# A change to a kernel

A Trainium2 kernel in Tile for eight cores. Each change is traced through the code before it is run; then its result is given, and at the end why.

## The inputs

From the reference program:

~~~python
kernel_name = 'mk_conv_seq_d1_conv_nchw512_r2_c1aab3'
_drawn_inputs = setup_float32
def setup_float32(seed: int=0):
    np.random.seed(seed)
    _w = jnp.asarray
    def _rec_inputs():
        import jax
        import jax.numpy as jnp
        _gk = jax.random.key(0)
        x = 7.22e-05 + 1 * jax.random.normal(jax.random.fold_in(_gk, 1), (4, 256, 32, 32), jnp.float32)
        return x
    x = _rec_inputs()
    def _L0_conv_setup():
        import jax, jax.numpy as jnp
        import numpy as np
        C = 256
        CQK = C // 8
        key = jax.random.key(0)
        ks = jax.random.split(key, 7)
        s = 0.02
        x = jax.random.normal(ks[0], (4, C, 32, 32), dtype=jnp.float32)
        Wq = jax.random.normal(ks[1], (CQK, C), dtype=jnp.float32) * s
        bq = jnp.zeros((CQK,), dtype=jnp.float32)
        Wk = jax.random.normal(ks[2], (CQK, C), dtype=jnp.float32) * s
        bk = jnp.zeros((CQK,), dtype=jnp.float32)
        Wv = jax.random.normal(ks[3], (C, C), dtype=jnp.float32) * s
        bv = jnp.zeros((C,), dtype=jnp.float32)
        return {'x': x, 'Wq': Wq, 'bq': bq, 'Wk': Wk, 'bk': bk, 'Wv': Wv, 'bv': bv}
    _L0_conv_all = _L0_conv_setup()
    _L0_conv_in = {k: v for k, v in _L0_conv_all.items() if k in ('Wq', 'bq', 'Wk', 'bk', 'Wv', 'bv')}
    del _L0_conv_all
    return {'x': x, 'L0_conv_Wq': _L0_conv_in['Wq'], 'L0_conv_bq': _L0_conv_in['bq'], 'L0_conv_Wk': _L0_conv_in['Wk'], 'L0_conv_bk': _L0_conv_in['bk'], 'L0_conv_Wv': _L0_conv_in['Wv'], 'L0_conv_bv': _L0_conv_in['bv']}
def setup_float32(seed=0):
    import zlib
    import numpy as np
    out = dict(_drawn_inputs(seed))
    spreads = {'L0_conv_bq': (0.0, 0.8), 'L0_conv_bk': (0.0, 0.8), 'L0_conv_bv': (0.0, 0.1)}
    factors = {'L0_conv_Wq': 4.268, 'L0_conv_Wk': 4.042, 'L0_conv_Wv': 3.241}
    for name, (base, spread) in spreads.items():
        noise = np.random.default_rng([zlib.crc32(name.encode()), seed]).standard_normal(out[name].shape)
        drawn = base * np.exp(spread * noise) if base else spread * noise
        out[name] = jnp.asarray(drawn.astype(out[name].dtype))
    for name, factor in factors.items():
        out[name] = (out[name] * factor).astype(out[name].dtype)
    return out
def setup_inputs():
    return {k: jnp.asarray(v).astype(jnp.bfloat16) for k, v in setup_float32(0).items()}
~~~

## The kernel

This version passes the check below.

~~~python
import concourse.bass as bass
from concourse import mybir
from concourse.libnrt import (
    PhysicalAddress,
    get_dma_mask_from_physical,
    logical_to_physical_core_id,
)
from concourse.masks import make_identity
P = 128
BF = mybir.dt.bfloat16
F32 = mybir.dt.float32
ACT = mybir.ActivationFunctionType
ALU = mybir.AluOpType
AX = mybir.AxisListType
ENG = mybir.EngineType
NT = 4
VW = 130
def input_shard_spec():
    return {
        "x": (("core_b", "core_a"), None, None, None),
        "L0_conv_Wv": ("hbm", None),
    }
def kernel(tc, ins, outs):
    nc = tc.nc
    x = ins["x"].rearrange("b (k p) h w -> p (b k) (h w)", p=P)
    out = outs[0].rearrange("b (k p) h w -> p (b k) (h w)", p=P).rearrange(
        "p a (t j) -> p a t j", t=NT
    )
    wq, wk, wv = ins["L0_conv_Wq"], ins["L0_conv_Wk"], ins["L0_conv_Wv"]
    bq, bk, bv = ins["L0_conv_bq"], ins["L0_conv_bk"], ins["L0_conv_bv"]
    def place(arm):
        rank = arm.logical % 8
        base = arm.logical - rank
        phys = [
            logical_to_physical_core_id(base + r, arm.node_id_4, trn_type="TRN2")
            for r in range(8)
        ]
        return rank, phys
    def batch(rank):
        core_a, core_b = rank // 4, rank // 2 % 2
        return core_b * 2 + core_a
    with (
        tc.sbuf_pool(name="sb", bufs=1) as sb,
        tc.sbuf_pool(name="wk", bufs=2) as wkp,
        tc.psum_pool(name="ps", bufs=1) as psp,
    ):
        x_sb = sb.tile([P, 2, 1024], BF, name="x_sb")
        wq_sb = sb.tile([32, 256], BF, name="wq_sb")
        wk_sb = sb.tile([32, 256], BF, name="wk_sb")
        wv_sb = sb.tile([P, 256], BF, name="wv_sb")
        bq_sb = sb.tile([P, 1], BF, name="bq_sb")
        bk_sb = sb.tile([P, 1], BF, name="bk_sb")
        bv_sb = sb.tile([P, 2], BF, name="bv_sb")
        bv32 = sb.tile([P, 2], F32, name="bv32")
        xb = sb.tile([P, 2, NT, P], F32, name="xb")
        full = [sb.tile([P, 4, 2, 2, P], BF, name=f"full{i}") for i in range(NT)]
        ident = sb.tile([P, P], BF, name="ident")
        warm = sb.tile([P, 512], BF, name="warm")
        negid = sb.tile([P, P], BF, name="negid")
        wkT = sb.tile([P, 2, P], BF, name="wkT")
        wqT = sb.tile([P, 2, P], BF, name="wqT")
        wvT = sb.tile([P, 2, P], BF, name="wvT")
        vT = sb.tile([P, 2, 8, VW], BF, name="vT")
        ka = sb.tile([P, 1024], BF, name="ka")
        qd = sb.tile([P, NT, P], BF, name="qd")
        junk = sb.tile([P, 512], BF, name="junk")
        with tc.collective(
            replica_groups=[list(range(8))],
            shared_outs=[vT[:], *(t[:] for t in full)],
            sems=NT * 2 + 1,
        ) as cc:
            vsem = cc.sems[NT * 2]
            with tc.manual_schedule(
                engines={ENG.PE, ENG.Activation, ENG.DVE, ENG.SP, ENG.Pool}
            ):
                nc.sync.dma_start(out=wk_sb[:], in_=wk[:, :])
                nc.scalar.dma_start(out=x_sb[:, :, 0:512], in_=x[:, :, 0:512])
                nc.sync.dma_start(out=wq_sb[:], in_=wq[:, :])
                nc.scalar.dma_start(out=x_sb[:, :, 512:1024], in_=x[:, :, 512:1024])
                nc.sync.dma_start(out=wv_sb[:], in_=wv[:, :])
                nc.sync.dma_start(out=bk_sb[96:128, :], in_=bk[:].unsqueeze(1))
                nc.sync.dma_start(out=bq_sb[96:128, :], in_=bq[:].unsqueeze(1))
                nc.vector.memset(warm[:], 0.0)
                nc.vector.memset(qd[0:96], 0.0)
                hp = nc.tensor.partition_id() % 2
                tab = wkp.tile([P, 1], F32, name="tab")
                nc.scalar.activation(tab[:], warm[:, 0:1], ACT.Exp)
                make_identity(nc, ident[:])
                nc.gpsimd.memset(ka[0:96], -1.0)
                nc.gpsimd.tensor_scalar(negid[:], ident[:], -1.0, None, op0=ALU.mult)
                nc.gpsimd.dma_start(out=bv_sb[:], in_=bv[:].rearrange("(k p) -> p k", p=P))
                hg = nc.gpsimd.partition_id() % 2
                nc.gpsimd.memset(vT[:, 0, :, P:VW], 1.0)
                nc.gpsimd.tensor_copy(bv32[:], bv_sb[:])
                x_t = x_sb[:].rearrange("p k (t h i) -> p k t h i", t=NT, h=2)
                def residual(f, ch):
                    k = hg if ch == 0 else 1 - hg
                    nc.gpsimd.tensor_scalar(
                        xb[:, ch, 2 * f : 2 * f + 2, :],
                        x_t[:, bass.ds(k, 1), 2 * f : 2 * f + 2, bass.ds(hg, 1), :],
                        bv32[:, bass.ds(k, 1)],
                        None,
                        op0=ALU.add,
                    )
                def bank(i, shape, name, dt=F32):
                    return psp.tile(shape, dt, name=name, offset=2048 * i)
                pwm = bank(4, [P, 512], "pwm")
                def warm_up(cols):
                    nc.tensor.matmul(
                        pwm[:, 0:cols], warm[:, 0:P], warm[:, 0:cols], start=True, stop=True
                    )
                warm_up(512)
                pw = {}
                def w_trans(w, b, src):
                    pw[w] = bank(b, [P, 2, 32], f"pw{w}", BF)
                    for kc in range(2):
                        nc.tensor.transpose(
                            pw[w][:, kc, :], src[:, kc * P : (kc + 1) * P], ident[0:32, 0:32]
                        )
                def w_evac(copy, w, dst):
                    copy(
                        dst[:].rearrange("p k (g d) -> p k g d", g=4),
                        pw[w][:].unsqueeze(2).to_broadcast([P, 2, 4, 32]),
                    )
                pk = {}
                pq = {}
                def k_mm(i, b, lo, n):
                    pk[i] = bank(b, [P, n], f"pk{i}")
                    for kc in range(2):
                        nc.tensor.matmul(
                            pk[i][:],
                            wkT[:, kc, :],
                            x_sb[:, kc, lo : lo + n],
                            start=kc == 0,
                            stop=kc == 1,
                        )
                def q_mm(it, b, n):
                    pq[it] = bank(b, [P, n, P], f"pq{it}")
                    for kc in range(2):
                        nc.tensor.matmul(
                            pq[it][:],
                            wqT[:, kc, :],
                            x_t[:, kc, it : it + n, bass.ds(hp, 1), :],
                            start=kc == 0,
                            stop=kc == 1,
                        )
                def add_bias(eng, dst, src, b):
                    if eng is nc.vector:
                        nc.vector.tensor_scalar(dst, src, b[96:128, :], None, op0=ALU.add)
                    else:
                        nc.scalar.activation(dst, src, ACT.Identity, bias=b[96:128, :])
                def k_evac(eng, i, lo, n):
                    add_bias(eng, ka[96:128, lo : lo + n], pk[i][96:128], bk_sb)
                def q_evac(eng, it, n):
                    add_bias(eng, qd[96:128, it : it + n, :], pq[it][96:128], bq_sb)
                def s1_half(it, h):
                    if isinstance(s1[it], list):
                        return s1[it][h][:]
                    return s1[it][:, h * 512 : (h + 1) * 512]
                def s1_mm(it, h):
                    nc.tensor.matmul(
                        s1_half(it, h),
                        qd[:, it, :],
                        ka[:, h * 512 : (h + 1) * 512],
                        start=True,
                        stop=True,
                    )
                def v_proj(c):
                    pv = bank((7, 3)[c], [P, 4, P], f"pv{c}")
                    for j in range(4):
                        jt = c * 4 + j
                        for kc in range(2):
                            nc.tensor.matmul(
                                pv[:, j, :],
                                x_sb[:, kc, jt * P : (jt + 1) * P],
                                wvT[:, kc, :],
                                start=kc == 0,
                                stop=kc == 1,
                            )
                    return pv
                def v_evac(c, pv):
                    nc.scalar.copy(vT[:, 0, c * 4 : (c + 1) * 4, 0:P], pv[:])
                row_max, nm = {}, {}
                s1, s2, e, acc, rec = {}, {}, {}, {}, {}
                def max_part(it, h):
                    src = s1_half(it, h)
                    if h == 0:
                        row_max[it] = wkp.tile([P, 1], F32, name="mh")
                        nm[it] = wkp.tile([P, 1], F32 if it else BF, name="mf" if it else "m")
                        nc.vector.reduce_max(row_max[it][:], src, axis=AX.X)
                    else:
                        nc.vector.tensor_scalar(
                            junk[:],
                            src,
                            row_max[it][:],
                            None,
                            op0=ALU.max,
                            op1=ALU.max,
                            accum_out=nm[it][:],
                        )
                def full_max(it):
                    nm[it] = wkp.tile([P, 1], F32, name="mf")
                    nc.vector.reduce_max(nm[it][:], s1[it][:], axis=AX.X)
                def make_diag(eng, it):
                    for lo, hi in ((0, 96), (96, 128)):
                        eng.tensor_scalar(
                            qd[0 : hi - lo, it, lo:hi],
                            ident[lo:hi, lo:hi],
                            nm[it][lo:hi, :],
                            None,
                            op0=ALU.mult,
                        )
                def sT_mm(it, b, halves=(0, 1)):
                    if 0 in halves:
                        s2[it] = [bank(b + h, [P, 4, P], f"s2_{it}_{h}") for h in range(2)]
                    for h in halves:
                        for j in range(4):
                            jt = h * 4 + j
                            nc.tensor.matmul(
                                s2[it][h][:, j, :],
                                ka[:, jt * P : (jt + 1) * P],
                                qd[:, it, :],
                                start=it > 0 or j == 0,
                                stop=it > 0,
                            )
                def sub_max(it, h):
                    nc.tensor.matmul(
                        s2[it][h][:],
                        nm[it][:, 0:1].to_broadcast([P, P]),
                        negid[:].unsqueeze(1).to_broadcast([P, 4, P]),
                        start=False,
                        stop=True,
                    )
                def exp(it, h):
                    if h == 0:
                        e[it] = wkp.tile([P, 8, P], BF, name="e")
                    nc.scalar.activation(e[it][:, h * 4 : (h + 1) * 4, :], s2[it][h][:], ACT.Exp)
                def av(it, ch, lo, hi):
                    if lo == 0 and ch == 0:
                        acc[it] = [
                            bank((0, 6, 0, 2)[it] + c, [P, 512], f"acc{it}_{c}") for c in range(2)
                        ]
                    n = P + 1 - ch
                    for jt in range(lo, hi):
                        nc.tensor.matmul(
                            acc[it][ch][:, 0:n],
                            e[it][:, jt, :],
                            vT[:, ch, jt, 0:n],
                            start=jt == 0,
                            stop=jt == 7,
                        )
                def recip(it):
                    rec[it] = wkp.tile([P, 1], F32, name="r")
                    nc.vector.reciprocal(rec[it][:], acc[it][0][:, P : P + 1])
                o = {}
                def scale(it, ch):
                    o[it, ch] = wkp.tile([P, P], BF, name=f"o{ch}")
                    nc.scalar.activation(
                        o[it, ch][:], acc[it][ch][:, 0:P], ACT.Copy, scale=rec[it][:]
                    )
                def pT(it, ch):
                    return acc[it][ch][:, 256:320].bitcast(BF)
                def out_t(it, ch):
                    nc.tensor.transpose(pT(it, ch), o[it, ch][:], ident[:])
                def finish(it, ch):
                    nc.vector.tensor_tensor(
                        full[it][:, 0, ch, 0, :], pT(it, ch), xb[:, ch, it, :], op=ALU.add
                    )
                def scale_v(it, ch):
                    o[it, ch] = wkp.tile([P, P], BF, name=f"o{ch}")
                    nc.vector.tensor_scalar(
                        o[it, ch][:], acc[it][ch][:, 0:P], rec[it][:], None, op0=ALU.mult
                    )
                w_trans("k", 5, wk_sb)
                w_evac(nc.vector.tensor_copy, "k", wkT)
                warm_up(512)
                warm_up(512)
                w_trans("q", 6, wq_sb)
                w_evac(nc.scalar.copy, "q", wqT)
                k_mm(0, 0, 0, 256)
                k_evac(nc.scalar, 0, 0, 256)
                k_mm(1, 1, 256, 256)
                k_evac(nc.scalar, 1, 256, 256)
                q_mm(0, 5, 1)
                q_evac(nc.vector, 0, 1)
                k_mm(2, 2, 512, 256)
                k_evac(nc.scalar, 2, 512, 256)
                pwv = bank(7, [P, 2, P], "pwv", BF)
                for kc in range(2):
                    nc.tensor.transpose(
                        pwv[:, kc, :], wv_sb[:, kc * P : (kc + 1) * P], ident[:]
                    )
                nc.vector.tensor_copy(wvT[:], pwv[:])
                k_mm(3, 3, 768, 256)
                k_evac(nc.scalar, 3, 768, 256)
                s1[0] = [bank(4 + h, [P, 512], f"s1_0_{h}") for h in range(2)]
                s1_mm(0, 0)
                max_part(0, 0)
                q_mm(1, 6, 1)
                q_evac(nc.scalar, 1, 1)
                pv0 = v_proj(0)
                v_evac(0, pv0)
                s1_mm(0, 1)
                max_part(0, 1)
                pv1 = v_proj(1)
                v_evac(1, pv1)
                q_mm(2, 2, 2)
                q_evac(nc.scalar, 2, 2)
                s1[1] = bank(0, [P, 1024], "s1_1")
                s1_mm(1, 0)
                s1_mm(1, 1)
                residual(0, 0)
                residual(0, 1)
                residual(1, 0)
                for arm in tc.SwitchCoreId([ENG.Pool], n=256):
                    rank, phys = place(arm)
                    peer = rank ^ 1
                    pa = PhysicalAddress.from_phys(phys[peer])
                    mask = get_dma_mask_from_physical(phys[rank], phys[peer])
                    cc.remote_dma(
                        vT[:, 1].rearrange("p j c -> p (j c)"),
                        vT[:, 0].rearrange("p j c -> p (j c)"),
                        remote_sem=vsem,
                        pid=pa.pnc,
                        routing_id=pa.rid,
                        dma_engine_mask=mask,
                    )
                    cc.wait_inc(vsem, bin(mask).count("1"), acquire=[vT[:, 1]])
                for h in range(2):
                    sT_mm(0, 6, (h,))
                    sub_max(0, h)
                    exp(0, h)
                s1[2] = bank(2, [P, 1024], "s1_2")
                s1_mm(2, 0)
                s1_mm(2, 1)
                full_max(1)
                make_diag(nc.gpsimd, 1)
                residual(1, 1)
                av(0, 0, 0, 4)
                s1[3] = [bank(4 + h, [P, 512], f"s1_3_{h}") for h in range(2)]
                s1_mm(3, 0)
                full_max(2)
                av(0, 0, 4, 8)
                recip(0)
                make_diag(nc.vector, 2)
                av(0, 1, 0, 8)
                scale(0, 0)
                scale(0, 1)
                max_part(3, 0)
                sT_mm(1, 6)
                exp(1, 0)
                exp(1, 1)
                s1_mm(3, 1)
                out_t(0, 0)
                finish(0, 0)
                out_t(0, 1)
                finish(0, 1)
                max_part(3, 1)
                sT_mm(2, 2)
                exp(2, 0)
                exp(2, 1)
                av(1, 0, 0, 8)
                recip(1)
                make_diag(nc.vector, 3)
                av(1, 1, 0, 8)
                scale(1, 0)
                scale(1, 1)
                av(2, 0, 0, 4)
                sT_mm(3, 4, (0,))
                exp(3, 0)
                out_t(1, 0)
                finish(1, 0)
                sT_mm(3, 4, (1,))
                exp(3, 1)
                out_t(1, 1)
                finish(1, 1)
                av(2, 0, 4, 8)
                recip(2)
                scale_v(2, 0)
                av(2, 1, 0, 8)
                scale_v(2, 1)
                out_t(2, 0)
                finish(2, 0)
                av(3, 0, 0, 4)
                out_t(2, 1)
                finish(2, 1)
                av(3, 1, 0, 4)
                av(3, 0, 4, 8)
                recip(3)
                scale_v(3, 0)
                av(3, 1, 4, 8)
                scale(3, 1)
                out_t(3, 0)
                finish(3, 0)
                out_t(3, 1)
                finish(3, 1)
            for arm in tc.SwitchCoreId([ENG.Pool, ENG.SP], n=256):
                rank, phys = place(arm)
                masks = [get_dma_mask_from_physical(phys[r], phys[0]) for r in range(1, 8)]
                if rank == 0:
                    for it in range(NT):
                        for g in range(2):
                            src = full[it][:, 2 * g : 2 * g + 2]
                            n_in = sum(
                                2 * bin(masks[r - 1]).count("1")
                                for r in range(1, 8)
                                if batch(r) // 2 == g
                            )
                            cc.wait_inc(cc.sems[it * 2 + g], n_in, acquire=[src])
                            nc.sync.dma_start(
                                out=out[:, 4 * g : 4 * g + 4, it],
                                in_=src.rearrange("p b k h i -> p (b k) (h i)"),
                            )
                else:
                    pa = PhysicalAddress.from_phys(phys[0])
                    b, h = batch(rank), rank % 2
                    for it in range(NT):
                        for ch in range(2):
                            cc.remote_dma(
                                full[it][:, b, ch ^ h, h, :],
                                full[it][:, 0, ch, 0, :],
                                remote_sem=cc.sems[it * 2 + b // 2],
                                pid=pa.pnc,
                                routing_id=pa.rid,
                                dma_engine_mask=masks[rank - 1],
                            )
~~~

## The check

Each version is built for the chip and then run in the instruction-level simulator with its race detector on. The run must end, and the outputs must be finite and agree with the reference within bounds. A version can fail by a data race, a semaphore race, a deadlock, NaN or inf, wrong values, a read of memory that it has not written, or a refusal by the build. The simulator fills memory that was never written with NaN and refuses most reads of bytes that still belong to an earlier tile. Tile gives a tile its slot at its first write; tiles of one tag take their slots in the order in which the code first writes them, while other ready work may be reordered; a deadlock over slots is found when the kernel is built.

## Change 1, to the kernel above

~~~diff
--- before.py
+++ after.py
@@ -61,6 +61,8 @@
         wqT = sb.tile([P, 2, P], BF, name="wqT")
         wvT = sb.tile([P, 2, P], BF, name="wvT")
         vT = sb.tile([P, 2, 8, VW], BF, name="vT")
+        kk = sb.tile([P, 1024], BF, name="kk")
+        qq = sb.tile([P, NT, P], BF, name="qq")
         ka = sb.tile([P, 1024], BF, name="ka")
         qd = sb.tile([P, NT, P], BF, name="qd")
         junk = sb.tile([P, 512], BF, name="junk")
@@ -73,23 +75,27 @@
             with tc.manual_schedule(
                 engines={ENG.PE, ENG.Activation, ENG.DVE, ENG.SP, ENG.Pool}
             ):
+                def four(b):
+                    return b[:].unsqueeze(0).to_broadcast([4, 32])
                 nc.sync.dma_start(out=wk_sb[:], in_=wk[:, :])
-                nc.scalar.dma_start(out=x_sb[:, :, 0:512], in_=x[:, :, 0:512])
-                nc.sync.dma_start(out=wq_sb[:], in_=wq[:, :])
-                nc.scalar.dma_start(out=x_sb[:, :, 512:1024], in_=x[:, :, 512:1024])
-                nc.sync.dma_start(out=wv_sb[:], in_=wv[:, :])
-                nc.sync.dma_start(out=bk_sb[96:128, :], in_=bk[:].unsqueeze(1))
-                nc.sync.dma_start(out=bq_sb[96:128, :], in_=bq[:].unsqueeze(1))
+                nc.scalar.dma_start(out=x_sb[:, :, 0:256], in_=x[:, :, 0:256])
+                nc.sync.dma_start(out=x_sb[:, :, 256:512], in_=x[:, :, 256:512])
+                nc.scalar.dma_start(out=wq_sb[:], in_=wq[:, :])
+                nc.sync.dma_start(out=x_sb[:, :, 512:768], in_=x[:, :, 512:768])
+                nc.scalar.dma_start(out=wv_sb[:], in_=wv[:, :])
+                nc.sync.dma_start(out=x_sb[:, :, 768:1024], in_=x[:, :, 768:1024])
                 nc.vector.memset(warm[:], 0.0)
                 nc.vector.memset(qd[0:96], 0.0)
                 hp = nc.tensor.partition_id() % 2
                 tab = wkp.tile([P, 1], F32, name="tab")
                 nc.scalar.activation(tab[:], warm[:, 0:1], ACT.Exp)
+                nc.gpsimd.dma_start(out=bk_sb[:], in_=four(bk))
                 make_identity(nc, ident[:])
-                nc.gpsimd.memset(ka[0:96], -1.0)
-                nc.gpsimd.tensor_scalar(negid[:], ident[:], -1.0, None, op0=ALU.mult)
+                nc.gpsimd.dma_start(out=bq_sb[:], in_=four(bq))
+                nc.gpsimd.tensor_scalar(negid[:], ident[:], -0.25, None, op0=ALU.mult)
                 nc.gpsimd.dma_start(out=bv_sb[:], in_=bv[:].rearrange("(k p) -> p k", p=P))
                 hg = nc.gpsimd.partition_id() % 2
+                nc.gpsimd.memset(ka[0:96], -1.0)
                 nc.gpsimd.memset(vT[:, 0, :, P:VW], 1.0)
                 nc.gpsimd.tensor_copy(bv32[:], bv_sb[:])
                 x_t = x_sb[:].rearrange("p k (t h i) -> p k t h i", t=NT, h=2)
@@ -110,6 +116,7 @@
                         pwm[:, 0:cols], warm[:, 0:P], warm[:, 0:cols], start=True, stop=True
                     )
                 warm_up(512)
+                warm_up(256)
                 pw = {}
                 def w_trans(w, b, src):
                     pw[w] = bank(b, [P, 2, 32], f"pw{w}", BF)
@@ -146,40 +153,41 @@
                         )
                 def add_bias(eng, dst, src, b):
                     if eng is nc.vector:
-                        nc.vector.tensor_scalar(dst, src, b[96:128, :], None, op0=ALU.add)
+                        nc.vector.tensor_scalar(dst, src, b[:], None, op0=ALU.add)
                     else:
-                        nc.scalar.activation(dst, src, ACT.Identity, bias=b[96:128, :])
+                        nc.scalar.activation(dst, src, ACT.Identity, bias=b[:])
                 def k_evac(eng, i, lo, n):
-                    add_bias(eng, ka[96:128, lo : lo + n], pk[i][96:128], bk_sb)
+                    add_bias(eng, kk[:, lo : lo + n], pk[i][:], bk_sb)
                 def q_evac(eng, it, n):
-                    add_bias(eng, qd[96:128, it : it + n, :], pq[it][96:128], bq_sb)
+                    add_bias(eng, qq[:, it : it + n, :], pq[it][:], bq_sb)
                 def s1_half(it, h):
                     if isinstance(s1[it], list):
                         return s1[it][h][:]
                     return s1[it][:, h * 512 : (h + 1) * 512]
-                def s1_mm(it, h):
+                def s1_mm(it, h, rows=slice(0, P)):
                     nc.tensor.matmul(
                         s1_half(it, h),
-                        qd[:, it, :],
-                        ka[:, h * 512 : (h + 1) * 512],
+                        qq[rows, it, :],
+                        kk[rows, h * 512 : (h + 1) * 512],
                         start=True,
                         stop=True,
                     )
-                def v_proj(c):
-                    pv = bank((7, 3)[c], [P, 4, P], f"pv{c}")
-                    for j in range(4):
+                pv = {}
+                def v_proj(c, lo=0, hi=4):
+                    if lo == 0:
+                        pv[c] = bank((2, 3)[c], [P, 4, P], f"pv{c}")
+                    for j in range(lo, hi):
                         jt = c * 4 + j
                         for kc in range(2):
                             nc.tensor.matmul(
-                                pv[:, j, :],
+                                pv[c][:, j, :],
                                 x_sb[:, kc, jt * P : (jt + 1) * P],
                                 wvT[:, kc, :],
                                 start=kc == 0,
                                 stop=kc == 1,
                             )
-                    return pv
-                def v_evac(c, pv):
-                    nc.scalar.copy(vT[:, 0, c * 4 : (c + 1) * 4, 0:P], pv[:])
+                def v_evac(c):
+                    nc.scalar.copy(vT[:, 0, c * 4 : (c + 1) * 4, 0:P], pv[c][:])
                 row_max, nm = {}, {}
                 s1, s2, e, acc, rec = {}, {}, {}, {}, {}
                 def max_part(it, h):
@@ -211,7 +219,7 @@
                             op0=ALU.mult,
                         )
                 def sT_mm(it, b, halves=(0, 1)):
-                    if 0 in halves:
+                    if it not in s2:
                         s2[it] = [bank(b + h, [P, 4, P], f"s2_{it}_{h}") for h in range(2)]
                     for h in halves:
                         for j in range(4):
@@ -220,8 +228,25 @@
                                 s2[it][h][:, j, :],
                                 ka[:, jt * P : (jt + 1) * P],
                                 qd[:, it, :],
-                                start=it > 0 or j == 0,
-                                stop=it > 0,
+                                start=True,
+                                stop=True,
+                            )
+                def group(g):
+                    return slice(32 * g, 32 * g + 32)
+                def s1_and_sT():
+                    s1[1] = bank(0, [P, 1024], "s1_1")
+                    s2[0] = [bank(6 + h, [P, 4, P], f"s2_0_{h}") for h in range(2)]
+                    for h in range(2):
+                        s1_mm(1, h, group(h))
+                    for j in range(4):
+                        for h in range(2):
+                            jt = h * 4 + j
+                            nc.tensor.matmul(
+                                s2[0][h][:, j, :],
+                                kk[group(2 + h), jt * P : (jt + 1) * P],
+                                qq[group(2 + h), 0, :],
+                                start=j == 0,
+                                stop=False,
                             )
                 def sub_max(it, h):
                     nc.tensor.matmul(
@@ -236,7 +261,7 @@
                         e[it] = wkp.tile([P, 8, P], BF, name="e")
                     nc.scalar.activation(e[it][:, h * 4 : (h + 1) * 4, :], s2[it][h][:], ACT.Exp)
                 def av(it, ch, lo, hi):
-                    if lo == 0 and ch == 0:
+                    if it not in acc:
                         acc[it] = [
                             bank((0, 6, 0, 2)[it] + c, [P, 512], f"acc{it}_{c}") for c in range(2)
                         ]
@@ -274,44 +299,51 @@
                 w_trans("k", 5, wk_sb)
                 w_evac(nc.vector.tensor_copy, "k", wkT)
                 warm_up(512)
-                warm_up(512)
-                w_trans("q", 6, wq_sb)
-                w_evac(nc.scalar.copy, "q", wqT)
                 k_mm(0, 0, 0, 256)
                 k_evac(nc.scalar, 0, 0, 256)
+                w_trans("q", 6, wq_sb)
+                w_evac(nc.vector.tensor_copy, "q", wqT)
                 k_mm(1, 1, 256, 256)
                 k_evac(nc.scalar, 1, 256, 256)
                 q_mm(0, 5, 1)
                 q_evac(nc.vector, 0, 1)
                 k_mm(2, 2, 512, 256)
                 k_evac(nc.scalar, 2, 512, 256)
+                k_mm(3, 3, 768, 256)
+                k_evac(nc.scalar, 3, 768, 256)
                 pwv = bank(7, [P, 2, P], "pwv", BF)
                 for kc in range(2):
                     nc.tensor.transpose(
                         pwv[:, kc, :], wv_sb[:, kc * P : (kc + 1) * P], ident[:]
                     )
                 nc.vector.tensor_copy(wvT[:], pwv[:])
-                k_mm(3, 3, 768, 256)
-                k_evac(nc.scalar, 3, 768, 256)
                 s1[0] = [bank(4 + h, [P, 512], f"s1_0_{h}") for h in range(2)]
                 s1_mm(0, 0)
                 max_part(0, 0)
                 q_mm(1, 6, 1)
                 q_evac(nc.scalar, 1, 1)
-                pv0 = v_proj(0)
-                v_evac(0, pv0)
+                v_proj(0, 0, 2)
                 s1_mm(0, 1)
                 max_part(0, 1)
-                pv1 = v_proj(1)
-                v_evac(1, pv1)
+                v_proj(0, 2, 4)
+                v_evac(0)
+                s1_and_sT()
                 q_mm(2, 2, 2)
                 q_evac(nc.scalar, 2, 2)
-                s1[1] = bank(0, [P, 1024], "s1_1")
-                s1_mm(1, 0)
-                s1_mm(1, 1)
+                v_proj(1)
+                v_evac(1)
+                for h in range(2):
+                    sub_max(0, h)
+                    exp(0, h)
+                s1[2] = [bank(2 + h, [P, 512], f"s1_2_{h}") for h in range(2)]
+                s1[3] = [bank(4 + h, [P, 512], f"s1_3_{h}") for h in range(2)]
+                for g, (it, h) in enumerate(((2, 0), (2, 1), (3, 0), (3, 1))):
+                    s1_mm(it, h, group(g))
+                for f in range(2):
+                    nc.gpsimd.tensor_copy(
+                        ka[96:128, f * 512 : (f + 1) * 512], kk[96:128, f * 512 : (f + 1) * 512]
+                    )
                 residual(0, 0)
-                residual(0, 1)
-                residual(1, 0)
                 for arm in tc.SwitchCoreId([ENG.Pool], n=256):
                     rank, phys = place(arm)
                     peer = rank ^ 1
@@ -326,73 +358,71 @@
                         dma_engine_mask=mask,
                     )
                     cc.wait_inc(vsem, bin(mask).count("1"), acquire=[vT[:, 1]])
-                for h in range(2):
-                    sT_mm(0, 6, (h,))
-                    sub_max(0, h)
-                    exp(0, h)
-                s1[2] = bank(2, [P, 1024], "s1_2")
-                s1_mm(2, 0)
-                s1_mm(2, 1)
+                nc.gpsimd.tensor_copy(qd[96:128, 1:NT, :], qq[96:128, 1:NT, :])
+                residual(0, 1)
                 full_max(1)
-                make_diag(nc.gpsimd, 1)
+                make_diag(nc.vector, 1)
+                sT_mm(1, 6, (0,))
+                max_part(2, 0)
+                av(0, 0, 0, 4)
+                exp(1, 0)
+                sT_mm(1, 6, (1,))
+                max_part(2, 1)
+                av(0, 0, 4, 8)
+                max_part(3, 0)
+                exp(1, 1)
+                av(1, 0, 0, 4)
+                av(0, 1, 0, 8)
+                av(1, 0, 4, 8)
+                make_diag(nc.gpsimd, 2)
+                residual(1, 0)
                 residual(1, 1)
-                av(0, 0, 0, 4)
-                s1[3] = [bank(4 + h, [P, 512], f"s1_3_{h}") for h in range(2)]
-                s1_mm(3, 0)
-                full_max(2)
-                av(0, 0, 4, 8)
                 recip(0)
-                make_diag(nc.vector, 2)
-                av(0, 1, 0, 8)
+                av(1, 1, 0, 4)
+                max_part(3, 1)
                 scale(0, 0)
                 scale(0, 1)
-                max_part(3, 0)
-                sT_mm(1, 6)
-                exp(1, 0)
-                exp(1, 1)
-                s1_mm(3, 1)
+                sT_mm(2, 2, (0,))
+                recip(1)
+                scale(1, 0)
+                out_t(0, 1)
+                make_diag(nc.vector, 3)
                 out_t(0, 0)
+                finish(0, 1)
+                av(1, 1, 4, 8)
+                sT_mm(2, 2, (1,))
+                exp(2, 0)
+                out_t(1, 0)
+                sT_mm(3, 4, (0,))
                 finish(0, 0)
-                out_t(0, 1)
-                finish(0, 1)
-                max_part(3, 1)
-                sT_mm(2, 2)
-                exp(2, 0)
                 exp(2, 1)
-                av(1, 0, 0, 8)
-                recip(1)
-                make_diag(nc.vector, 3)
-                av(1, 1, 0, 8)
-                scale(1, 0)
-                scale(1, 1)
+                scale_v(1, 1)
+                exp(3, 0)
                 av(2, 0, 0, 4)
-                sT_mm(3, 4, (0,))
-                exp(3, 0)
-                out_t(1, 0)
+                out_t(1, 1)
+                sT_mm(3, 4, (1,))
+                av(2, 0, 4, 8)
                 finish(1, 0)
-                sT_mm(3, 4, (1,))
+                av(2, 1, 0, 4)
+                finish(1, 1)
+                recip(2)
+                av(2, 1, 4, 8)
+                av(3, 0, 0, 4)
+                scale_v(2, 0)
                 exp(3, 1)
-                out_t(1, 1)
-                finish(1, 1)
-                av(2, 0, 4, 8)
-                recip(2)
-                scale_v(2, 0)
-                av(2, 1, 0, 8)
-                scale_v(2, 1)
+                scale(2, 1)
                 out_t(2, 0)
                 finish(2, 0)
-                av(3, 0, 0, 4)
+                av(3, 0, 4, 8)
                 out_t(2, 1)
+                recip(3)
+                av(3, 1, 0, 8)
+                scale(3, 0)
+                out_t(3, 0)
+                scale(3, 1)
+                out_t(3, 1)
                 finish(2, 1)
-                av(3, 1, 0, 4)
-                av(3, 0, 4, 8)
-                recip(3)
-                scale_v(3, 0)
-                av(3, 1, 4, 8)
-                scale(3, 1)
-                out_t(3, 0)
                 finish(3, 0)
-                out_t(3, 1)
                 finish(3, 1)
             for arm in tc.SwitchCoreId([ENG.Pool, ENG.SP], n=256):
                 rank, phys = place(arm)
~~~

### Trace

1. Inventory of the diff.
- New SBUF tiles `kk` [P,1024] and `qq` [P,4,P], 3 KiB per partition together.
- Loads: `x_sb` in four quarters over two queues; `bk_sb` and `bq_sb` on all 128 partitions through `four`, issued from Pool.
- `negid` becomes -0.25; the `ka` memset moves later; one extra `warm_up(256)`.
- Evacuations write `kk` and `qq`; `s1_mm` gains `rows`; `v_proj` is split and uses banks 2 and 3.
- `sT_mm` has start and stop True; `s1_and_sT` is new, on 32-row groups, banks 0, 1, 6, 7.
- `s1[2]` becomes two tiles (banks 2, 3); Pool copies `kk` and `qq` into `ka` and `qd`; the tail is reordered.

2. Loads. The quarters 0:256, 256:512, 512:768 and 768:1024 cover `x_sb`; `wk`, `wq` and `wv` are each still loaded. `four(b)` is [4,32] with an outer step of 0 and the destination is [128,1]: 128 elements on each side, and partition 32g+d receives b[d]. Is a repeated source legal? The Trainium skill says that a DMA source may repeat, as a broadcast; only a destination must name each element once. Whether the builder accepts unequal shapes of equal count is not shown in the printed lines. No dtype changes and every step is expressible.

3. Does every group of 32 rows hold a full K and Q? `w_evac` broadcasts to [P,2,4,32], so columns 32g+d of `wkT` and `wqT` hold weight row d for g=0..3. `pk[i]` and `pq[it]` therefore carry four copies, and the bias has four copies too. `kk` columns come in four evacuations of 256, and `qq` is written for it=0, it=1, then 2 and 3. All 128 partitions are written before their readers.

4. Scale of the scores. `s1_mm(0,h)` uses all 128 rows: the sum is 4S, so `nm[0]` is 4·max. `sub_max` yields the sum over p of nm[p]·negid[p,i] = -0.25·4·max = -max. The transposed scores for tile 0 use 32 rows and give S. The exponent receives S - max. For it=1, 2 and 3, `s1_mm` gets a group of 32 rows and gives S; `make_diag` puts max in `qd` and `ka[0:96]` is -1, so `sT_mm` gives S - max. Rounding 4·max to bf16 shifts numerator and denominator of a row alike. The factors agree.

5. Row tiles and banks. In `s1_and_sT`, rows 0-31 write bank 0, rows 32-63 bank 1, rows 64-95 bank 6, rows 96-127 bank 7. In the later loop g=0..3 write banks 2, 3, 4, 5. Do two row tiles share a bank at one time? The Trainium skill forbids different row tiles in one bank at the same time; here each group has its own. `sub_max(0,0)` then writes bank 6 with the full array, in another tiling mode than the 32-row matmuls; the skill also states that MATMULs start and complete in program order.

6. Accumulation bits in `s2[0]`. For bank 6: j=0 start clears the bank's bits, j=1..3 find clear bits and overwrite their own columns, and `sub_max` with `start=False` adds onto all 512 columns. The alternating h writes bank 7, a different zero region. For it>0 each `sT_mm` column block is a single complete matmul, so clearing bits harms nothing. `av` groups of ch 0 and ch 1 sit in separate banks. `out_t(1,0)` falls after av(1,1) completes and is in bank 6 anyway; `out_t(2,0)` interleaves only with bank 2 work.

7. `ka` and `qd` after the rewrite. `ka[0:96]` is memset by Pool and `ka[96:128]` copied in two halves before the switch. `qd[96:128,1:4]` is copied after the switch; `qd[0:96]` was zeroed by the DVE. `qd[96:128,0]` has no writer: is it read? The old `sT_mm(0,...)` is gone and `s1_mm` reads `qq`; `sT_mm` runs for 1, 2, 3 only. Nobody reads it.

8. PSUM tiles in order.
- Bank 2: pk2, pv0, pq2, s1_2_0, s2_2_0, acc3_0. `v_evac(0)` precedes `q_mm(2,2)`, `q_evac` precedes `s1_mm(2,0)`, `max_part(2,0)` precedes `sT_mm(2,2,(0,))`, `exp(2,0)` precedes `av(3,0,0,4)`.
- Bank 3: pk3, pv1, s1_2_1, s2_2_1, acc3_1, with readers ahead likewise.
- Banks 0 and 1: `full_max(1)` precedes acc0; `finish(0,0)` and `finish(0,1)` precede `av(2,0,0,4)`.
- Banks 6 and 7: pq1 and pwv are evacuated before s2_0; `exp(0,h)` precedes s2_1; `exp(1,0)` precedes acc1_0 and `exp(1,1)` precedes `av(1,1,0,4)`.
- Banks 4 and 5: `max_part(0,h)` precedes s1_3; `max_part(3,0)` and `max_part(3,1)` precede s2_3.
Each old tile's last accessor is earlier in the code, so slot waits point backwards.

9. Pool tags with two buffers. "mf" is first written for nm1, nm2, nm3; nm3 at `max_part(3,1)` follows `make_diag(nc.vector, 1)`. "e": `exp(2,0)` follows `av(0,1,0,8)`, and `exp(3,0)` follows `av(1,1,4,8)`. "r": `recip(2)` follows `scale(0,1)`; `recip(3)` follows `scale_v(1,1)`. "o0" and "o1": `scale_v(2,0)` follows `out_t(0,0)`, `scale(2,1)` follows `out_t(0,1)`, and the last pair follows `out_t(1,0)` and `out_t(1,1)`. "mh": `max_part(3,0)` follows `max_part(0,1)`. No tag needs a third slot.

10. Cross-core wait. Pool now waits on `vsem` before copying `qd`. Could both cores of a pair block? The send needs `vT[:, 0]`, filled by both `v_evac` calls and the Pool memset; none needs Pool work after the wait. The peer sends before it waits. The semaphore count is unchanged, and the first reader of `vT[:, 1]`, `av(0,1,0,8)`, stands after the acquire.

11. Residuals and finishes. `residual(0,0)`, `(0,1)`, `(1,0)`, `(1,1)` all appear before `finish(0,1)`, the first reader of `xb`. All eight `finish` calls remain, so every `full` block sent is written. Pool's new copies touch SBUF only; `make_diag(nc.gpsimd, 2)` reads SBUF `nm[2]` and `ident`. DVE `scale_v(1,1)` has one PSUM tensor and one scalar.

12. Weighing. No data fault is found. The riskiest access is the row-grouped pass into `s2[0]` followed by full-height `sub_max`; `start=j == 0` with one bank per h closes it, and -0.25 matches the fourfold maximum. The residue is the [4,32] to [128,1] DMA shape, which the printed lines do not settle. The forecast is a pass.

Verdict before the run: it passes the check (chance of passing: 82 in 100).

### Result

The version passed the check.

## Why change 1 passed

A near version read memory that it had not written, or went out of bounds:

~~~text
concourse.bass_interp.WorkerFailure: Worker process crashed during simulation: 1 (exit code 1), 2 (exit code 1), 3 (exit code 1), 4 (exit code 1), 5 (exit code 1), 6 (exit code 1), 7 (exit code 1), 8 (exit code 1)
Worker 1 raised RuntimeError: Attempt to read data for sbuf tensor xb_111 (id: 14) accessed memory that's uninitialized
(The other workers' errors are in this exception's `raised`, and on stderr.)
~~~

From that version to this one:

~~~diff
--- before.py
+++ after.py
@@ -376,4 +376,6 @@
                 av(1, 0, 4, 8)
                 make_diag(nc.gpsimd, 2)
+                residual(1, 0)
+                residual(1, 1)
                 recip(0)
                 av(1, 1, 0, 4)
@@ -423,6 +425,4 @@
                 finish(3, 0)
                 finish(3, 1)
-                residual(1, 0)
-                residual(1, 1)
             for arm in tc.SwitchCoreId([ENG.Pool, ENG.SP], n=256):
                 rank, phys = place(arm)
~~~

The place where it could most easily have broken is the order of `residual` and `finish` over `xb`. `residual(f, ch)` writes `xb[:, ch, 2 * f : 2 * f + 2, :]`, so `residual(1, 0)` and `residual(1, 1)` fill tiles 2 and 3. `finish(it, ch)` reads `xb[:, ch, it, :]`; for tiles 2 and 3 the first reader in code order is `finish(2, 0)`. This version writes both residuals straight after `make_diag(nc.gpsimd, 2)`, ahead of every `finish`, so each read follows its write.

In the near version the two calls stood after `finish(3, 1)`. The message says that a read of `xb_111` met uninitialized memory. It does not name the reader; `finish(2, 0)` is likely. A write that comes later in the code gives an earlier read nothing to wait for. That rule rests on the code order and the message.

The row-grouped scores hold too. `kk` and `qq` carry four copies of K and Q, so tile 0's 128-row maximum is 4 times the true one and `-0.25` in `negid` restores it. Each concurrent 32-row group writes its own bank, as the Trainium skill's rule on row tiles requires. How the chip behaves is not run.

The trace in hindsight. The forecast was right. Step 11 decided it: it places all four residuals before `finish(0,1)`, the first reader of `xb`. Step 10 is false in "Pool now waits on `vsem` before copying `qd`": by default `cc.wait_inc` executes nothing and holds no engine; this core's later accesses to `vT[:, 1]` wait for the count, first `av(0, 1, 0, 8)`. Its conclusion of no deadlock stands. Step 12 ranked the row-grouped pass as riskiest, while the near version failed on `xb`; step 11 had already closed that. The result settles step 2's open doubt: the [4,32] source into [128,1] is accepted by the build. The recounts of banks, slots and the factor 4 agree.

To carry over. When a change moves calls that fill slices of one buffer, map each call's index range to the first reader of that range and check that the writer stands earlier in the code.
